# A change to a kernel

A Trainium2 kernel in raw Bass. Each change is traced through the code before it is run; then its result is given, and at the end why.

## The inputs

From the reference program:

~~~python
kernel_name = 'mk_vit_tower_cls_d1_tok_img1024_r4_d35e48'
~~~

The reference program's inputs, by name, type and shape:

~~~text
x: float32 [4, 512, 256, 4]
cls_tok: float32 [1, 1, 256]
L0_tok_W0: float32 [512, 256]
L0_tok_W1: float32 [512, 256]
L0_tok_Wo: float32 [256, 512]
L0_attn_Wq1: float32 [256, 256]
L0_attn_Wq2: float32 [256, 256]
L0_attn_Wk1: float32 [256, 256]
L0_attn_Wk2: float32 [256, 256]
L0_attn_Wv: float32 [256, 512]
L0_attn_Wc: float32 [512, 256]
L0_attn_lq1: float32 [16, 16]
L0_attn_lk1: float32 [16, 16]
L0_attn_lq2: float32 [16, 16]
L0_attn_lk2: float32 [16, 16]
L0_ffn_router_w: float32 [64, 256]
L0_ffn_correction_bias: float32 [64]
L0_ffn_up_w: float32 [64, 256, 128]
L0_ffn_down_w: float32 [64, 128, 256]
L0_ffn_shared_up_w: float32 [256, 512]
L0_ffn_shared_down_w: float32 [512, 256]
~~~

## The kernel

This version passes the check below. Parts that the changes do not touch are left out, as marked.

~~~python
from contextlib import ExitStack
import math
import concourse.bass as bass
from concourse import mybir
ALU = mybir.AluOpType
ACT = mybir.ActivationFunctionType
F32 = mybir.dt.float32
BF16 = mybir.dt.bfloat16
F32R = mybir.dt.float32r
AX_X = mybir.AxisListType.X
LN_EPS = 1e-05
LAMBDA_INIT = 0.8 - 0.6 * math.exp(-0.3 * (2 - 1))
ROUTE_SCALE = 2.5
MASKED = -1.0e30
def wait(eng, sem, value):
    if not (isinstance(value, int) and value <= 0):
        eng.wait_ge(sem, value)
def vit_layer(nc, x, cls_tok, W0, W1, Wo, Wq1, Wq2, Wk1, Wk2, Wv, Wc, lq1, lk1, lq2, lk2,
              router_w, correction_bias, up_w, down_w, shared_up_w, shared_down_w, out):
    B, S, D, E = x.shape
    P = 128
    T = S + 1
# ... lines 23 to 25 left out
    H = lq1.shape[0]
    HS = lq1.shape[1]
    VD = 2 * HS
    HG = P // (2 * HS)
    NG = H // HG
    XT = S // P
    NQ = S // P
    NR = NQ + 1
    rn = [P] * NQ + [T - S]
    N = B * T
# ... lines 36 to 38 left out
    I = up_w.shape[2]
# ... lines 40 to 51 left out
    with ExitStack() as ctx:
        def sb(name, shape, dt=F32):
            return ctx.enter_context(nc.sbuf_tensor(name, shape, dt))
        def sem(name):
            return ctx.enter_context(nc.semaphore(name))
        ps = ctx.enter_context(nc.psum_tensor("ps", [P, 8, 512], F32))
        TC = 3 * HS
        ident = sb("ident", [P, P])
        identb = sb("identb", [P, P], BF16)
        causal = sb("causal", [P, P], BF16)
# ... lines 62 to 71 left out
        unused = sb("unused", [P, 1])
        lam_in = sb("lam_in", [P, 4, H, HS])
        lam_s = sb("lam_s", [P, 2, H])
        neg_lam = sb("neg_lam", [P, H])
        lam_diag = sb("lam_diag", [H, H])
        neg_lam_col = sb("neg_lam_col", [H, 1])
        w0t = sb("w0t", [P, DC, DE])
        w1t = sb("w1t", [P, DC, DE])
        wot = sb("wot", [P, EC, D])
        wq = sb("wq", [P, DC, NG * P])
        wk = sb("wk", [P, DC, NG * P])
        wv = sb("wv", [P, DC, H * VD])
        wc = sb("wc", [P, H * VD // P, D])
        xraw = sb("xraw", [P, XT, D * E])
        xt_tok = sb("xt_tok", [P, DC, S])
        gate = sb("gate", [P, 2, S // 2])
        hid_tok = sb("hid_tok", [P, EC, T])
        h = sb("h", [P, NR, D])
        st6 = sb("st6", [P, NR, 6])
        mv = sb("mv", [P, NR, 2])
        rs = sb("rs", [P, NR])
        xh = sb("xh", [P, 2, D])
        xt = sb("xt", [P, DC, T])
        qs = sb("qs", [P, 2, NG, T + 1], F32R)
        ks = sb("ks", [P, 2, NG, T + 1], F32R)
        q4 = sb("q4", [P, 2, S], F32R)
        k4 = sb("k4", [P, 2, S], F32R)
        v = sb("v", [P, NR, H * VD])
        po = [P * i * (i + 1) // 2 for i in range(NQ + 1)]
        pr = sb("pr", [P, 2, 2, po[NQ]])
        negm = sb("negm", [P, 2, NQ, 2])
        lsum = sb("lsum", [P, 2, 2, NQ])
        rc = sb("rc", [P, 2, 2, NQ])
        coef = sb("coef", [P, 2, NQ])
        att_t = sb("att_t", [P, po[NQ]])
        yraw = sb("yraw", [P, HG * NQ, VD])
        ytail = sb("ytail", [1, H, VD])
        y = sb("y", [P, HG * NQ, VD])
        ysum = sb("ysum", [P, 2, HG * NQ])
        ysq = sb("ysq", [P, HG * NQ, VD])
        yrs = sb("yrs", [P, HG * NQ])
        yn = sb("yn", [P, NR, H * VD])
        yt = sb("yt", [P, H * VD // P, P])
        o = sb("o", [P, NR, D])
        pt = sb("pt", [TC, T])
        pt2 = sb("pt2", [H, T])
        negt = sb("negt", [TC, 1])
        lt = sb("lt", [TC, 1])
        lt2 = sb("lt2", [H, 1])
        rt = sb("rt", [H, 2])
        ct = sb("ct", [H, 1])
        att_tail = sb("att_tail", [P, NR * H])
        tm = sb("tm", [H, H * VD])
        names = """consts_in wtok_in wattn_in x_in pool_const dve_const setup lam_exp wt_ps wt_even wt_odd
            x_ps x_sb gu_ps gate_sb hid_sb to_ps h_sb st_sb mv_sb veps_sb rs_sb xh_sb xht_ps xht_sb
            qk_ps hi_sb lo_sb qkt_ps qkt_hi qkt_lo qblk_sb v_ps v_sb rp_ps rpq_sb rpk_sb
            ts_ps tmax_sb texp_sb tcopy_sb tstep tatt_sb tt_ps tt_sb tv_ps tm_sb ty_ps ty_sb
            s_ps max_sb exp_sb coef_sb att_sb att_ps attt_even attt_odd pv_ps y_sb
            nstep yc_sb ysq_sb yvar_sb yrs_sb yrs_scaled yn_sb yt_ps yt_sb pc_ps pc_sb h_out o_out""".split()
        sems = {n: sem(n) for n in names}
        (consts_in, wtok_in, wattn_in, x_in, pool_const, dve_const, setup, lam_exp, wt_ps, wt_even, wt_odd,
         x_ps, x_sb, gu_ps, gate_sb, hid_sb, to_ps, h_sb, st_sb, mv_sb, veps_sb, rs_sb, xh_sb, xht_ps, xht_sb,
         qk_ps, hi_sb, lo_sb, qkt_ps, qkt_hi, qkt_lo, qblk_sb, v_ps, v_sb, rp_ps, rpq_sb, rpk_sb,
         ts_ps, tmax_sb, texp_sb, tcopy_sb, tstep, tatt_sb, tt_ps, tt_sb, tv_ps, tm_sb, ty_ps, ty_sb,
         s_ps, max_sb, exp_sb, coef_sb, att_sb, att_ps, attt_even, attt_odd, pv_ps, y_sb,
# ... lines 137 to 140 left out
        BG = 7
        SLOTS = H * NQ
# ... lines 143 to 145 left out
        last_slot = SLOTS - 1 + L_PV
        V_ORDER = (0, NQ, 1, 2, 3)
        NORM_Y = 3
        flat = pr[:, :, :, :].rearrange("p a b n -> p (a b n)")
# ... lines 150 to 153 left out
        for raw, dst in ((w0_raw, w0t), (w1_raw, w1t)):
# ... lines 155 to 163 left out
        def schedule(first, last):
# ... lines 165 to 169 left out
            for sl in range(SLOTS):
# ... lines 171 to 179 left out
            for i in V_ORDER:
                place("v", i, 0)
            for i in range(NR):
                place("yt", i, -1, 2 * NORM_Y)
                place("pc", i, -1)
            for kind in ("tt", "tv", "ty"):
                place(kind, 0, 0)
            for kind, i in token_pieces():
                if kind == "xh" and i == 0:
                    place(kind, i, 1, free[0] + 2 * NQ)
                else:
                    place(kind, i, 1)
            for j in range(2 * NG):
                place("qk", j, 1, 2 * (NQ * (HG * (j // 2 + 1) - 1) - 1))
            if not last:
                at[2 * SLOTS].append(("rp", 0, 1))
                at[2 * SLOTS + 2].append(("rp", 1, 1))
            return at
        prologue = ([(k, i, 0) for k, i in token_pieces()] + [("qk", j, 0) for j in range(2 * NG)]
                    + [("rp", 0, 0), ("rp", 1, 0)])
        plan = schedule(False, False)
        slot_of = {piece: k // 2 for k, at_k in enumerate(plan) for piece in at_k}
# ... lines 202 to 207 stand in the diff
                    "v": (v_sb, t * NR + (i + 1)), "tt": (tt_sb, t + 1), "tv": (tm_sb, t + 1), "ty": (ty_sb, t + 1),
                    "rp": ((rpq_sb, rpk_sb)[i % 2], t * H + (i // 2 + 1)),
                    "yt": (yt_sb, t * NR + (i + 1)), "pc": (pc_sb, t * NR + (i + 1))}[kind]
        block = ctx.enter_context(nc.Block())
        def load_x(sp, b):
            sp.dma_start(xraw[:, :, :], x[b].rearrange("(t p) d e -> p t (d e)", p=P)).then_inc(x_in, 16)
        @block.sync
        def _(sp):
            load_x(sp, 0)
            sp.dma_start(w0_raw, W0.rearrange("(c p) d -> p c d", p=P)).then_inc(wtok_in, 16)
            sp.dma_start(w1_raw, W1.rearrange("(c p) d -> p c d", p=P)).then_inc(wtok_in, 16)
            sp.dma_start(wo_raw, Wo.rearrange("(c p) d -> p c d", p=P)).then_inc(wtok_in, 16)
            for k, w in enumerate((lq1, lk1, lq2, lk2)):
                sp.dma_start(lam_in[:, k, :, :], w.partition_broadcast(P)).then_inc(consts_in, 16)
            sp.dma_start(cls_row[0:1, :], cls_tok.rearrange("a b d -> (a b) d")).then_inc(consts_in, 16)
            for w, dst in (((Wq1, Wq2), wq), ((Wk1, Wk2), wk)):
                for m in range(2):
                    for c in range(DC):
                        sp.dma_start(dst[:, c, :].rearrange("p (j m k) -> p j m k", m=2, k=HS)[:, :, m, :],
                                     w[m][c * P:(c + 1) * P, :].rearrange("p (j k) -> p j k", k=HS)
                                     ).then_inc(wattn_in, 16)
            sp.dma_start(wv[:, :, :], Wv.rearrange("(c p) d -> p c d", p=P)).then_inc(wattn_in, 16)
            sp.dma_start(wc[:, :, :], Wc.rearrange("(c p) d -> p c d", p=P)).then_inc(wattn_in, 16)
            def store(b, ready, src, dst, done):
                for i in range(NR):
                    sp.wait_ge(ready, b * NR + (i + 1))
                    sp.dma_start(dst[bass.ds(b * T + P * i, rn[i]), :], src[0:rn[i], i, :]).then_inc(done, 16)
# ... lines 235 to 240 left out
            with sp.Fori(1, B - 2) as b:
# ... lines 242 to 245 left out
            store(B - 3, pc_sb, o, o_dram, o_out)
            store(B - 1, h_sb, h, h_dram, h_out)
            store(B - 2, pc_sb, o, o_dram, o_out)
            store(B - 1, pc_sb, o, o_dram, o_out)
            sp.wait_ge(h_out, 16 * NR * B)
            sp.wait_ge(o_out, 16 * NR * B)
        @block.gpsimd
        def _(pool):
            nc.gpsimd.memset(ident[:, :], 0.0).then_inc(pool_const, 1)
            nc.gpsimd.memset(causal[:, :], 0.0).then_inc(pool_const, 1)
# ... lines 256 to 263 left out
            nc.gpsimd.affine_select(out=causal[:, :], in_=causal[:, :], compare_op=ALU.is_ge, fill=MASKED,
# ... lines 265 to 271 left out
            nc.gpsimd.tensor_copy(identb[:, :], ident[:, :]).then_inc(pool_const, 1)
# ... lines 273 to 277 left out
                nc.gpsimd.tensor_tensor(rs[:, :], rs[:, :], neg_half[:, 0:NR], ALU.pow).then_inc(rs_sb, 1)
            def head_scale(b, k):
                m = 1 if k == 0 else P
                pool.wait_ge(yc_sb, b * NN + (k + 1))
                nc.gpsimd.tensor_tensor(ysq[0:m, :, :], y[0:m, :, :], y[0:m, :, :], ALU.mult).then_inc(ysq_sb, 1)
                pool.wait_ge(yvar_sb, b * NN + (k + 1))
                nc.gpsimd.tensor_tensor(yrs[0:m, :], ysum[0:m, 1, :], neg_half[0:m, :], ALU.pow).then_inc(yrs_sb, 1)
            def batch(b, first, last):
                if not first:
                    head_scale(b - 1, NG)
                todo = [(centre_slot[k], k) for k in range(NG)]
                if not last:
                    todo.append((slot_of[("to", NR - 1, 1)], None))
                for _, k in sorted(todo, key=lambda e: e[0]):
                    if k is None:
                        norm_scale(b + 1)
                    else:
                        head_scale(b, k)
            norm_scale(0)
            batch(0, True, False)
            with pool.Fori(1, B - 1) as b:
                batch(b, False, False)
            batch(B - 1, False, True)
            head_scale(B - 1, NG)
        @block.scalar
        def _(act):
            act.wait_ge(dve_const, 5)
            nc.scalar.activation(lam_s[:, :, :], lam_s[:, :, :], ACT.Exp).then_inc(lam_exp, 1)
            for n, (_, dst) in enumerate(wt_jobs):
                if n % 2 == 0:
                    act.wait_ge(wt_ps, n + 1)
                    nc.scalar.copy(dst, ps[:, n % 8, 0:P]).then_inc(wt_even, 1)
            def piece(kind, i, t, bank):
                src = ps[:, bank, :]
                if kind == "x":
                    act.wait_ge(x_ps, t * DC + (i + 1))
                    wait(act, gu_ps, t * GU)
                    nc.scalar.copy(xt_tok[:, i, :], src).then_inc(x_sb, 1)
                elif kind == "gu":
                    act.wait_ge(gu_ps, t * GU + (i + 1))
                    wait(act, hid_sb, t * GU + max(i - 1, 0))
                    nc.scalar.activation(gate[:, i % 2, :], src[:, 0:S // 2], ACT.Relu).then_inc(gate_sb, 1)
                elif kind == "xh":
                    act.wait_ge(xht_ps, t * NR + (i + 1))
                    wait(act, v_ps, t * NR)
                    nc.scalar.copy(xt[:, :, P * i:P * i + rn[i]],
                                   src[:, 0:DC * rn[i]].rearrange("p (c n) -> p c n", c=DC)).then_inc(xht_sb, 1)
                elif kind == "qk":
                    g = i // 2
                    act.wait_ge(qk_ps, t * (2 * NG) + (i + 1))
                    wait(act, rp_ps, t * (2 * H) - 2 * H + 2 * HG * (g + 1))
                    dst = (qs, ks)[i % 2]
                    nc.scalar.activation(dst[:, 0, g, 0:S], src, ACT.Copy, scale=(HS ** -0.5, 1.0)[i % 2]
                                         ).then_inc(hi_sb, 1)
                elif kind == "qkt":
                    act.wait_ge(qkt_ps, t + 1)
                    wait(act, ts_ps, t)
                    nc.scalar.activation(qs[:, 0, :, S:T].rearrange("p g n -> p (g n)"), src[:, 0:NG], ACT.Copy,
                                         scale=HS ** -0.5)
                    nc.scalar.activation(ks[:, 0, :, S:T].rearrange("p g n -> p (g n)"), src[:, NG:2 * NG], ACT.Copy
                                         ).then_inc(qkt_hi, 1)
                elif kind == "v":
                    m = rn[i]
                    act.wait_ge(v_ps, t * NR + (V_ORDER.index(i) + 1))
                    wait(act, pv_ps, t * SLOTS)
                    wait(act, tv_ps, t)
                    nc.scalar.copy(v[0:m, i, :], src[0:m, :]).then_inc(v_sb, 1)
                elif kind == "rp" and i % 2 == 0:
                    n = i // 2
                    act.wait_ge(rp_ps, t * (2 * H) + (i + 1))
                    wait(act, s_ps, t * SLOTS + NQ * (n - 1))
                    nc.scalar.copy(q4[:, n % 2, :], src).then_inc(rpq_sb, 1)
                elif kind == "yt":
                    act.wait_ge(yt_ps, t * NR + (i + 1))
                    nc.scalar.copy(yt[:, :, 0:rn[i]],
                                   src[:, 0:H * VD // P * rn[i]].rearrange("p (c n) -> p c n", n=rn[i])
                                   ).then_inc(yt_sb, 1)
                elif kind == "pc":
                    act.wait_ge(pc_ps, t * NR + (i + 1))
                    nc.scalar.copy(o[0:rn[i], i, :], src[0:rn[i], 0:D]).then_inc(pc_sb, 1)
            def tail_exp(b):
                act.wait_ge(tmax_sb, b + 1)
                wait(act, tatt_sb, b)
                nc.scalar.activation(pt[:, :], ps[0:TC, 0:2, :].rearrange("p k n -> p (k n)")[:, 0:T], ACT.Exp,
                                     bias=negt[:, 0:1], accum_out=lt[:, 0:1]).then_inc(texp_sb, 1)
                act.wait_ge(texp_sb, b + 1)
                wait(act, tt_ps, b)
                nc.scalar.copy(pt2[:, :], pt[2 * HS:3 * HS, :])
                nc.scalar.copy(lt2[:, :], lt[2 * HS:3 * HS, :]).then_inc(tcopy_sb, 1)
            def batch(b, first, last):
                at = schedule(first, last)
                for s in range(last_slot + 1):
                    c = s - L_TURN - 1
                    if c >= 0 and c < SLOTS and c % 2 == 1:
                        i = c % NQ
                        act.wait_ge(att_ps, b * SLOTS + (c + 1))
# ... lines 374 to 380 stand in the diff
                        n, i = divmod(s, NQ)
                        nk = P * (i + 1)
# ... lines 383 to 396 stand in the diff
            batch(0, True, False)
            with act.Fori(1, B - 1) as b:
                batch(b, False, False)
            batch(B - 1, False, True)
            for k in range(2 * NR):
                piece(("yt", "pc")[k % 2], k // 2, B - 1, BG)
        @block.vector
        def _(dve):
            nc.vector.memset(mv[:, :, :], 1.0).then_inc(dve_const, 1)
            nc.vector.memset(hid_tok[:, :, 0:1], 0.0).then_inc(dve_const, 1)
            nc.vector.memset(sel[:, :, :, :, :].bitcast(F32), 0.0).then_inc(setup, 1)
            nc.vector.memset(blk[:, :, :], 0.0).then_inc(setup, 1)
            nc.vector.memset(qblk[:, :, :].bitcast(F32), 0.0).then_inc(setup, 1)
            nc.vector.memset(qs[:, :, :, T:T + 1].bitcast(F32), 0.0).then_inc(dve_const, 1)
            nc.vector.memset(ks[:, :, :, T:T + 1].bitcast(F32), 0.0).then_inc(dve_const, 1)
            dve.wait_ge(consts_in, 5 * 16)
            nc.vector.tensor_tensor(lam_in[:, 0:2, :, :], lam_in[:, 0:4:2, :, :], lam_in[:, 1:4:2, :, :], ALU.mult
                                    ).then_inc(setup, 1)
            dve.wait_ge(setup, 4)
            nc.vector.tensor_reduce(lam_s[:, :, :], lam_in[:, 0:2, :, :], AX_X, ALU.add).then_inc(dve_const, 1)
            dve.wait_ge(pool_const, 13)
            nc.vector.tensor_reduce(which[:, :, :], ident[:, :].rearrange("p (j m d) -> p j m d", m=2, d=HS), AX_X,
                                    ALU.add).then_inc(setup, 1)
            for qk, places in enumerate((((0, 1), (2, 3)), ((0, 2), (1, 3)))):
                for part in range(2):
                    for j in range(HG):
                        for c in places[part]:
                            cp = nc.vector.tensor_copy(
                                sel[:, qk, part, j, :].rearrange("p (m c d) -> p m c d", m=2, d=HS)[:, :, c, :],
                                ident[:, 2 * HS * j:2 * HS * (j + 1)].rearrange("p (m d) -> p m d", m=2))
            cp.then_inc(setup, 1)
            dve.wait_ge(setup, 6)
            for g in range(NG):
                for m in range(2):
                    cp = nc.vector.tensor_copy(blk[:, g, 2 * HS * m + HG * g:2 * HS * m + HG * (g + 1)],
                                               which[:, :, m])
            cp.then_inc(setup, 1)
# ... lines 434 to 440 left out
            nc.vector.tensor_reduce(neg_lam_col[:, :], lam_diag[:, :], AX_X, ALU.add).then_inc(setup, 1)
            for n, (_, dst) in enumerate(wt_jobs):
                if n % 2 == 1:
                    dve.wait_ge(wt_ps, n + 1)
                    nc.vector.tensor_copy(dst, ps[:, n % 8, 0:P]).then_inc(wt_odd, 1)
            dve.wait_ge(setup, 11)
            def piece(kind, i, t, bank):
                src = ps[:, bank, :]
                if kind == "gu":
# ... lines 450 to 452 left out
                    nc.vector.tensor_tensor(hid_tok[:, c, 1 + S // 2 * half:1 + S // 2 * (half + 1)], gate[:, i % 2, :],
                                            src[:, S // 2:S], ALU.mult).then_inc(hid_sb, 1)
                elif kind == "to":
# ... lines 456 to 458 left out
                    nc.vector.tensor_copy(h[0:m, i, :], src[0:m, 0:D]).then_inc(h_sb, 1)
# ... lines 460 to 466 left out
                elif kind == "qk":
# ... lines 468 to 470 left out
                    nc.vector.scalar_tensor_tensor(out=dst[:, 1, g, 0:S], in0=src, scalar=(HS ** -0.5, 1.0)[i % 2],
                                                   in1=dst[:, 0, g, 0:S].bitcast(F32), op0=ALU.mult,
                                                   op1=ALU.subtract).then_inc(lo_sb, 1)
                elif kind == "qkt":
                    dve.wait_ge(qkt_hi, t + 1)
                    for dst, a, sc in ((qs, 0, HS ** -0.5), (ks, NG, 1.0)):
                        lo = nc.vector.scalar_tensor_tensor(
                            out=dst[:, 1, :, S:T].rearrange("p g n -> p (g n)"), in0=src[:, a:a + NG], scalar=sc,
                            in1=dst[:, 0, :, S:T].bitcast(F32).rearrange("p g n -> p (g n)"), op0=ALU.mult,
# ... lines 480 to 482 left out
                    for part in range(2):
                        for g in range(NG):
                            q = nc.vector.tensor_scalar(qblk[:, part, TC * g:TC * (g + 1)], blk[:, g, :],
                                                        qs[:, part, g, S:T].bitcast(F32), None, ALU.mult)
                    q.then_inc(qblk_sb, 1)
                elif kind == "rp" and i % 2 == 1:
                    n = i // 2
                    dve.wait_ge(rp_ps, t * (2 * H) + (i + 1))
                    wait(dve, s_ps, t * SLOTS + NQ * (n - 1))
                    nc.vector.tensor_copy(k4[:, n % 2, :], src).then_inc(rpk_sb, 1)
                elif kind == "tt":
                    dve.wait_ge(tt_ps, t + 1)
                    nc.vector.tensor_copy(att_tail[:, 0:NQ * H], src[:, 0:NQ * H])
                    nc.vector.tensor_copy(att_tail[0:1, NQ * H:NR * H], src[0:1, NQ * H:NR * H]).then_inc(tt_sb, 1)
                elif kind == "tv":
                    dve.wait_ge(tv_ps, t + 1)
                    nc.vector.tensor_tensor(tm[:, :], own_head[:, :], src[0:H, :], ALU.mult).then_inc(tm_sb, 1)
                elif kind == "ty":
                    dve.wait_ge(ty_ps, t + 1)
                    nc.vector.tensor_copy(ytail[:, :, :].rearrange("p h d -> p (h d)"), src[0:1, :]
# ... lines 503 to 509 left out
            def tail_max(b):
                dve.wait_ge(ts_ps, b + 1)
                nc.vector.tensor_reduce(negt[:, :], ps[0:TC, 0:2, :].rearrange("p k n -> p (k n)")[:, 0:T], AX_X,
                                        ALU.max, negate=True).then_inc(tmax_sb, 1)
# ... lines 514 to 524 left out
            def coefs(b, n):
                dve.wait_ge(exp_sb, b * SLOTS + NQ * (n + 1))
# ... lines 527 to 532 left out
            def take_y(b, n):
                dve.wait_ge(pv_ps, b * SLOTS + NQ * (n + 1))
                nc.vector.tensor_tensor(yraw[:, NQ * (n % HG):NQ * (n % HG + 1), :],
                                        ps[:, YB, 0:NQ * VD].rearrange("p (i d) -> p i d", d=VD),
                                        rc[:, n % 2, 0, :].unsqueeze(2).to_broadcast([P, NQ, VD]), ALU.mult
                                        ).then_inc(y_sb, 1)
            def centre(b, k):
# ... lines 540 to 545 left out
                src = yraw if k else ytail
                nc.vector.tensor_reduce(ysum[0:m, 0, :], src[0:m, :, :], AX_X, ALU.add).then_inc(nstep, 1)
# ... lines 548 to 550 left out
                nc.vector.tensor_tensor(y[0:m, :, :], src[0:m, :, :],
                                        ysum[0:m, 0, :].unsqueeze(2).to_broadcast([m, HG * NQ, VD]), ALU.subtract
                                        ).then_inc(yc_sb, 1)
            def spread(b, k):
# ... lines 555 to 557 left out
                nc.vector.tensor_reduce(ysum[0:m, 1, :], ysq[0:m, :, :], AX_X, ALU.add).then_inc(nstep, 1)
# ... lines 559 to 566 left out
                dve.wait_ge(yrs_scaled, b * NN + (k + 1))
                if k == 0:
                    wait(dve, yt_ps, b * NR)
                    nc.vector.tensor_tensor(yn[0:1, NQ, :].rearrange("p (h d) -> p h d", d=VD), y[0:1, :, :],
                                            yrs[0:1, :].unsqueeze(2).to_broadcast([1, HG * NQ, VD]), ALU.mult
                                            ).then_inc(yn_sb, 1)
                    return
                for j in range(HG):
                    hd = HG * (k - 1) + j
                    last = nc.vector.tensor_tensor(
                        yn[:, 0:NQ, VD * hd:VD * (hd + 1)], y[:, NQ * j:NQ * (j + 1), :],
                        yrs[:, NQ * j:NQ * (j + 1)].unsqueeze(2).to_broadcast([P, NQ, VD]), ALU.mult)
                last.then_inc(yn_sb, 1)
            def batch(b, first, last):
                at = schedule(first, last)
                for s in range(last_slot + 1):
                    c = s - L_TURN - 1
                    if c >= 0 and c < SLOTS and c % 2 == 0:
                        i = c % NQ
                        dve.wait_ge(att_ps, b * SLOTS + (c + 1))
                        wait(dve, pv_ps, b * SLOTS + max(c - NQ + 1, 0))
                        nc.vector.tensor_copy(att_t[:, po[i]:po[i + 1]], ps[:, TP, 0:P * (i + 1)]
                                              ).then_inc(attt_even, 1)
# ... lines 590 to 599 stand in the diff
                        if i == 0:
                            coefs(b, n)
                        cut = slice(po[i], po[i + 1])
                        nc.vector.scalar_tensor_tensor(out=pr[:, n % 2, 0, cut], in0=pr[:, n % 2, 1, cut],
                                                       scalar=coef[:, n % 2, i:i + 1], in1=pr[:, n % 2, 0, cut],
                                                       op0=ALU.mult, op1=ALU.add).then_inc(att_sb, 1)
                    if not last:
                        if s == SLOTS:
                            tail_max(b + 1)
# ... lines 609 to 615 stand in the diff
                        for i in range(NR):
                            if norm_rows[i] == s:
                                normalise(b + 1, i)
                    if not first:
                        if s == 0:
                            centre(b - 1, NG)
                        if s == 1:
                            spread(b - 1, NG)
                        if s == NORM_Y - 1:
                            scale_y(b - 1, NG)
                    for k in range(NG):
                        if s == centre_slot[k]:
                            centre(b, k)
                        if s == centre_slot[k] + 1:
                            spread(b, k)
                        if s == centre_slot[k] + 3:
                            scale_y(b, k)
            for k, (kind, i, t) in enumerate(prologue):
                if kind == "xh":
                    normalise(t, i)
                piece(kind, i, t, k % 4)
            tail_max(0)
            tail_combine(0)
            batch(0, True, False)
            with dve.Fori(1, B - 1) as b:
                batch(b, False, False)
            batch(B - 1, False, True)
            centre(B - 1, NG)
            spread(B - 1, NG)
            scale_y(B - 1, NG)
        @block.tensor
        def _(pe):
            pe.wait_ge(pool_const, 13)
            pe.wait_ge(wtok_in, 3 * 16)
            pe.wait_ge(dve_const, 5)
            for n, (raw, _) in enumerate(wt_jobs):
                if n >= 8:
                    pe.wait_ge(wt_even if n % 2 == 0 else wt_odd, n // 2 - 3)
                nc.tensor.transpose(ps[:, n % 8, 0:P], raw, ident[:, :]).then_inc(wt_ps, 1)
            pe.wait_ge(wt_even, len(wt_jobs) // 2)
            pe.wait_ge(wt_odd, len(wt_jobs) // 2)
            pe.wait_ge(consts_in, 5 * 16)
            pe.wait_ge(setup, 7)
            def take_waits(dst):
                nc.tensor.matmul(dst[0:32, 0:2], ident[:, 0:32], ident[:, 0:2], start=True, stop=True)
            def piece(kind, i, t, bank):
                dst = ps[:, bank, :]
                if kind == "x":
                    pe.wait_ge(x_in, t * 16 + 16)
                    for q in range(XT):
                        xv = xraw[:, q, :].rearrange("p (d e) -> p d e", e=E)[:, i * P:(i + 1) * P, 0]
                        last = nc.tensor.transpose(dst[:, q * P:(q + 1) * P], xv, ident[:, :])
                    last.then_inc(x_ps, 1)
                elif kind == "gu":
                    c, half = divmod(i, 2)
                    cols = slice(S // 2 * half, S // 2 * (half + 1))
                    pe.wait_ge(x_sb, t * DC + DC)
                    for k, w in enumerate((w0t, w1t)):
                        for d in range(DC):
                            last = nc.tensor.matmul(dst[:, S // 2 * k:S // 2 * (k + 1)], w[:, d, c * P:(c + 1) * P],
                                                    xt_tok[:, d, cols], start=(d == 0), stop=(d == DC - 1))
# ... lines 677 to 696 left out
                elif kind == "qk":
# ... lines 698 to 700 left out
                    for d in range(DC):
                        last = nc.tensor.matmul(dst, w[:, d, g * P:(g + 1) * P], xt[:, d, 0:S],
                                                start=(d == 0), stop=(d == DC - 1))
                    last.then_inc(qk_ps, 1)
                elif kind == "qkt":
                    pe.wait_ge(xht_sb, t * NR + NR)
                    for j in range(2 * NG):
                        w, g = ((wq, wk)[j // NG], j % NG)
                        for d in range(DC):
                            last = nc.tensor.matmul(dst[:, j:j + 1], w[:, d, g * P:(g + 1) * P], xt[:, d, S:T],
# ... lines 711 to 718 left out
                elif kind == "rp":
                    n, qk = divmod(i, 2)
                    g, j = divmod(n, HG)
                    src = (qs, ks)[qk]
                    pe.wait_ge(lo_sb, t * (2 * NG) + (2 * g + qk + 1))
                    for part in range(2):
                        last = nc.tensor.matmul(dst, sel[:, qk, part, j, :], src[:, part, g, 0:S],
# ... lines 726 to 745 left out
                elif kind == "yt":
                    m = rn[i]
                    pe.wait_ge(yn_sb, t * NN + NN)
                    if m < P:
                        take_waits(dst)
                    for c in range(H * VD // P):
                        last = nc.tensor.transpose(dst[:, c * m:(c + 1) * m], yn[0:m, i, c * P:(c + 1) * P],
                                                   ident[0:m, 0:m])
                    last.then_inc(yt_ps, 1)
                elif kind == "pc":
                    m = rn[i]
                    pe.wait_ge(yt_sb, t * NR + (i + 1))
                    for c in range(H * VD // P):
                        last = nc.tensor.matmul(dst[0:m, 0:D], yt[:, c, 0:m], wc[:, c, :],
                                                start=(c == 0), stop=(c == H * VD // P - 1))
                    last.then_inc(pc_ps, 1)
            def tail_scores(b):
                wait(pe, exp_sb, b * SLOTS)
                pe.wait_ge(qblk_sb, b + 1)
                pe.wait_ge(lo_sb, b * (2 * NG) + 2 * NG)
                for a, z, bank in ((0, S, 0), (S, T + 1, 1)):
                    for g in range(NG):
                        for k in range(4):
                            last = nc.tensor.matmul(ps[:, bank, 0:z - a], qblk[:, k // 2, TC * g:TC * g + P],
# ... lines 770 to 775 stand in the diff
                if s >= 2:
                    pe.wait_ge(exp_sb, b * SLOTS + (s - 1))
                else:
                    pe.wait_ge(texp_sb, b + 1)
# ... lines 780 to 793 stand in the diff
                pe.wait_ge(att_sb, b * SLOTS + (c + 1))
                wait(pe, attt_even if c % 2 == 0 else attt_odd, b * (SLOTS // 2) + c // 2)
                for j in range(i + 1):
                    last = nc.tensor.transpose(ps[:, TP + c % 2, P * j:P * (j + 1)],
                                               pr[:, n % 2, 0, po[i] + P * j:po[i] + P * (j + 1)], ident[:, :])
                last.then_inc(att_ps, 1)
            def values(b, c):
                n, i = divmod(c, NQ)
                pe.wait_ge(attt_even if c % 2 == 0 else attt_odd, b * (SLOTS // 2) + (c // 2 + 1))
                if c == 0:
                    pe.wait_ge(v_sb, b * NR + NR)
                if i == 0:
                    wait(pe, y_sb, b * H + n)
                for j in range(i + 1):
# ... lines 808 to 820 stand in the diff
                for s in range(last_slot + 1):
                    if s < SLOTS:
                        scores(b, s)
# ... lines 824 to 836 stand in the diff
                    s2, v2 = left(k2, i2, t2)
                    pe.wait_ge(s2, v2)
                if kind == "qkt" and k:
                    pe.wait_ge(wattn_in, (2 * 2 * DC + 2) * 16)
                piece(kind, i, t, k % 4)
            for k2, i2, t2 in prologue[-4:]:
                s2, v2 = left(k2, i2, t2)
                pe.wait_ge(s2, v2)
            tail_scores(0)
# ... lines 846 to 857 stand in the diff
        def sem(name):
            return ctx.enter_context(nc.semaphore(name))
        ps = ctx.enter_context(nc.psum_tensor("ps2", [P, 8, 512], F32))
        ident = sb("ident2", [P, P])
        half = sb("half", [P, NT])
        zeros = sb("zeros", [P, DC * I + D])
        lower = sb("lower", [P, G, G])
        bias = sb("bias", [P, NX])
        rw_raw = sb("rw_raw", [P, D])
        rw_t = sb("rw_t", [P, DC, NX])
        acc = sb("acc", [P, NT, D])
        oacc = sb("oacc", [P, NT, D])
        st6 = sb("st62", [P, NT, 6])
        mv = sb("mv2", [P, NT, 2])
        rs = sb("rs2", [P, NT])
        x2 = sb("x2", [P, 2, D])
        x2t = sb("x2t", [P, DC, N])
        score = sb("score", [P, NT, NX])
        sfc = sb("sfc", [P, NT, NX])
        eq = sb("eq", [P, NT, NX])
        rest = sb("rest", [P, NT, NX])
        g1 = sb("g1", [P, NT, G])
# ... lines 880 to 886 left out
        UPW = slice(0, DC * I)
        DNW = slice(DC * I, WC)
# ... lines 889 to 940 left out
        def _(sp):
# ... lines 942 to 944 left out
            for k, (a, z) in enumerate(chunks):
                for src, dst in ((h_dram, acc), (o_dram, oacc)):
                    sp.dma_start(dst[:, a:z, :], src[P * a:P * z, :].rearrange("(t p) d -> p t d", p=P)
                                 ).then_inc(h2_in[k], 16)
            if full < NT:
                for src, dst in ((h_dram, acc), (o_dram, oacc)):
                    sp.dma_start(dst[0:tn[full], full, :], src[P * full:N, :]).then_inc(h2_in[4], 16)
# ... lines 952 to 982 left out
        def _(pool):
# ... lines 984 to 1015 left out
            for t in range(NT):
                cols = slice(P * t, P * t + tn[t])
# ... lines 1018 to 1039 left out
        def _(act):
            act.wait_ge(rw_ps, 1)
            nc.scalar.copy(rw_t[:, :, :], ps[:, 7, 0:DC * NX].rearrange("p (c n) -> p c n", c=DC)).then_inc(rw_sb, 1)
            for t in range(NT):
                n = tn[t]
                act.wait_ge(x2_ps, t + 1)
                nc.scalar.copy(x2t[:, :, P * t:P * t + n],
                               ps[:, UP + t % 2, 0:DC * n].rearrange("p (c n) -> p c n", c=DC))
                nc.scalar.copy(x2h[:, :, P * t:P * t + n],
                               ps[:, UP + t % 2, 0:DC * n].rearrange("p (c n) -> p c n", c=DC)).then_inc(x2h_sb, 1)
            for t in range(NT):
                act.wait_ge(logit_ps, t + 1)
                act.wait_ge(clear_sb, 2)
                nc.scalar.activation(score[0:tn[t], t, :], ps[0:tn[t], LG + t % 2, 0:NX], ACT.Exp, scale=-1.0
                                     ).then_inc(sig_sb, 1)
            def expert(n, k):
# ... lines 1056 to 1059 left out
                def high(u):
                    act.wait_ge(sq_sb, n * NU + (u + 1))
                    nc.scalar.copy(hid_h[:, k, u0[u]:u0[u + 1]], hid[:, k, u0[u]:u0[u + 1]]).then_inc(hidh_sb, 1)
                for u in range(NU):
                    act.wait_ge(up_ps, n * NU + (u + 1))
                    wait(act, sq_sb, n * NU + max(u - 1, 0))
                    nc.scalar.activation(r[:, u % 2, 0:u0[u + 1] - u0[u]], ps[:, UP + u, 0:u0[u + 1] - u0[u]], ACT.Relu
# ... lines 1067 to 1088 left out
        def _(dve):
# ... lines 1090 to 1126 left out
            def group_scores():
# ... lines 1128 to 1134 left out
                link(nc.vector.tensor_reduce(g1[:, :, :], grp, AX_X, ALU.max))
                link(nc.vector.tensor_tensor(eqg, grp, over(g1[:, :, :], GE), ALU.is_equal))
                link(nc.vector.tensor_reduce(gc[:, :, :], eqg, AX_X, ALU.add))
# ... lines 1138 to 1141 left out
                link(nc.vector.tensor_reduce(g2[:, :, :], resg, AX_X, ALU.max))
# ... lines 1143 to 1146 left out
            def pick_groups():
# ... lines 1148 to 1153 left out
                link(nc.vector.tensor_reduce(gc[:, :, :], eqg, AX_X, ALU.add))
# ... lines 1155 to 1157 left out
            def pick_experts():
# ... lines 1159 to 1166 left out
                link(nc.vector.tensor_reduce(wsum[:, :], eq[:, :, :], AX_X, ALU.add))
# ... lines 1168 to 1173 left out
            def low(n, k):
                for u in range(NU):
                    cols = slice(u0[u], u0[u + 1])
# ... lines 1177 to 1179 left out
            def add(n, k):
                for q in range(NP):
                    dve.wait_ge(down_ps, n * NP + (q + 1))
                    for t in range(2 * q, min(2 * q + 2, NT)):
                        m = tn[t]
                        w = 1.0 if k is None else cur[0:m, k, t:t + 1]
                        last = nc.vector.scalar_tensor_tensor(
                            out=acc[0:m, t, :], in0=ps[0:m, DN + q % 3, D * (t % 2):D * (t % 2 + 1)], scalar=w,
# ... lines 1188 to 1218 left out
        def _(pe):
            pe.wait_ge(pool_c2, 5)
            pe.wait_ge(w_in, 2 * 16)
            for c in range(DC):
                last = nc.tensor.transpose(ps[:, 7, c * NX:(c + 1) * NX], rw_raw[0:NX, c * P:(c + 1) * P],
                                           ident[0:NX, 0:NX])
            last.then_inc(rw_ps, 1)
            for t in range(NT):
# ... lines 1227 to 1230 left out
                for c in range(DC):
                    last = nc.tensor.transpose(ps[:, UP + t % 2, c * n:(c + 1) * n], x2[0:n, t % 2, c * P:(c + 1) * P],
# ... lines 1233 to 1236 left out
            for t in range(NT):
# ... lines 1238 to 1240 left out
                for c in range(DC):
                    last = nc.tensor.matmul(ps[0:n, LG + t % 2, 0:NX], x2t[:, c, P * t:P * t + n], rw_t[:, c, :],
# ... lines 1243 to 1249 left out
            def up(n, slot):
                pe.wait_ge(upl_sb, n + 1)
                for u in range(NU):
                    cols = slice(u0[u], u0[u + 1])
# ... lines 1254 to 1258 left out
                    for c in range(DC):
                        w = slice(I * c, I * (c + 1))
                        pairs += [(wh[:, slot, w], x2h[:, c, cols]), (wh[:, slot, w], x2l[:, c, cols]),
                                  (wl[:, slot, w], x2h[:, c, cols])]
                    products(ps[:, UP + u, 0:u0[u + 1] - u0[u]], pairs).then_inc(up_ps, 1)
            def down(n, k, slot):
                w = DNW
                pe.wait_ge(downl_sb, n + 1)
                for q in range(NP):
# ... lines 1268 to 1272 left out
                    for t in range(2 * q, min(2 * q + 2, NT)):
                        rows = slice(P * t, P * (t + 1))
                        pe.wait_ge(hidl_sb, n * NU + (upto[t] + 1))
                        last = products(ps[:, DN + q % 3, D * (t % 2):D * (t % 2 + 1)],
                                        [(hid_h[:, k, rows], wh[:, slot, w]), (hid_h[:, k, rows], wl[:, slot, w]),
                                         (hid_l[:, k, rows], wh[:, slot, w])])
# ... lines 1279 to 1319 left out
~~~

## The check

Each version is built for the chip and then run in the instruction-level simulator with its race detector on. The run must end, and the outputs must be finite and agree with the reference within bounds. A version can fail by a data race, a semaphore race, a deadlock, NaN or inf, wrong values, a read of memory that it has not written, or a refusal by the build. The simulator fills memory that was never written with NaN and refuses most reads of bytes that still belong to an earlier tile.

## Change 1, to the kernel above

~~~diff
--- before.py
+++ after.py
@@ -202,6 +202,13 @@
         last_piece = [piece for at_k in plan for piece in at_k][-1]
         centre_slot = [slot_of[("ty", 0, 0)] + 1] + [NQ * HG * k + L_PV for k in range(1, NG)]
         norm_rows = [slot_of[("xh", i, 1)] - 1 for i in range(NR)]
+        def bank_of(k):
+            return {(0, 1): 1, (1, 1): 3}.get((k // 2 % NQ, k % 2), BG) if k < 2 * SLOTS else BG
+        def score_view(i):
+            nk, k = P * (i + 1), 2 * (i % 2)
+            if 2 * nk <= 512:
+                return ps[:, k, :].rearrange("p (m n) -> p m n", m=2)[:, :, 0:nk]
+            return ps[:, k:k + 2, 0:nk]
         def left(kind, i, t):
             return {"x": (x_sb, t * DC + (i + 1)), "gu": (hid_sb, t * GU + (i + 1)), "to": (h_sb, t * NR + (i + 1)),
                     "xh": (xht_sb, t * NR + (i + 1)), "qk": (lo_sb, t * (2 * NG) + (i + 1)), "qkt": (qkt_lo, t + 1),
@@ -374,7 +381,7 @@
                         wait(act, pv_ps, b * SLOTS + max(c - NQ + 1, 0))
                         nc.scalar.copy(att_t[:, po[i]:po[i + 1]], ps[:, TP + 1, 0:P * (i + 1)]).then_inc(attt_odd, 1)
                     for kind, i, dt in at[2 * s]:
-                        piece(kind, i, b + dt, BG)
+                        piece(kind, i, b + dt, bank_of(2 * s))
                     if s == SLOTS // 2 and not first:
                         act.wait_ge(o_out, b * (NR * 16))
                     if s < SLOTS:
@@ -383,14 +390,14 @@
                         act.wait_ge(max_sb, b * SLOTS + (s + 1))
                         wait(act, att_ps, b * SLOTS + (s - 2 * NQ + 1 if n >= 2 else 0))
                         for m in range(2):
-                            e = nc.scalar.activation(pr[:, n % 2, m, po[i]:po[i] + nk], ps[:, 2 * (s % 2) + m, 0:nk],
+                            e = nc.scalar.activation(pr[:, n % 2, m, po[i]:po[i] + nk], score_view(i)[:, m, :],
                                                      ACT.Exp, bias=negm[:, n % 2, i, m:m + 1],
                                                      accum_out=lsum[:, n % 2, m, i:i + 1])
                         e.then_inc(exp_sb, 1)
                     if s == SLOTS + 1 and not last:
                         tail_exp(b + 1)
                     for kind, i, dt in at[2 * s + 1]:
-                        piece(kind, i, b + dt, BG)
+                        piece(kind, i, b + dt, bank_of(2 * s + 1))
             for k, (kind, i, t) in enumerate(prologue):
                 piece(kind, i, t, k % 4)
             tail_exp(0)
@@ -590,10 +597,10 @@
                     if s < SLOTS:
                         n, i = divmod(s, NQ)
                         dve.wait_ge(s_ps, b * SLOTS + (s + 1))
-                        nc.vector.tensor_reduce(negm[:, n % 2, i, :], ps[:, 2 * (s % 2):2 * (s % 2) + 2, 0:P * (i + 1)],
-                                                AX_X, ALU.max, negate=True).then_inc(max_sb, 1)
+                        nc.vector.tensor_reduce(negm[:, n % 2, i, :], score_view(i), AX_X, ALU.max, negate=True
+                                                ).then_inc(max_sb, 1)
                     for kind, i, dt in at[2 * s]:
-                        piece(kind, i, b + dt, BG)
+                        piece(kind, i, b + dt, bank_of(2 * s))
                     c = s - L_ATT
                     if c >= 0 and c < SLOTS:
                         n, i = divmod(c, NQ)
@@ -609,7 +616,7 @@
                         if s == SLOTS + 2:
                             tail_combine(b + 1)
                     for kind, i, dt in at[2 * s + 1]:
-                        piece(kind, i, b + dt, BG)
+                        piece(kind, i, b + dt, bank_of(2 * s + 1))
                     if s >= L_PV + NQ - 1 and (s - L_PV) % NQ == NQ - 1:
                         take_y(b, (s - L_PV) // NQ)
                     if not last:
@@ -770,6 +777,13 @@
                                                     ks[:, k % 2, g, a:z], start=(g == 0 and k == 0),
                                                     stop=(g == NG - 1 and k == 3))
                 last.then_inc(ts_ps, 1)
+            before = {}
+            def bank_free(b, bank):
+                if before.get(bank) is not None:
+                    kind, i, dt = before[bank]
+                    ready, value = left(kind, V_ORDER.index(i) if kind == "v" else i, b + dt)
+                    pe.wait_ge(ready, value)
+                    before[bank] = None
             def scores(b, s):
                 n, i = divmod(s, NQ)
                 nk = P * (i + 1)
@@ -780,14 +794,13 @@
                 if i == 0:
                     pe.wait_ge(rpq_sb, b * H + (n + 1))
                     pe.wait_ge(rpk_sb, b * H + (n + 1))
+                bank_free(b, {2: 1, 3: 3}.get(i))
+                dst = score_view(i)
                 for m in range(2):
                     r = slice(4 * HS * m, 4 * HS * (m + 1))
-                    dst = ps[:, 2 * (s % 2) + m, 0:nk]
-                    nc.tensor.matmul(dst, q4[r, n % 2, P * i:P * (i + 1)], k4[r, n % 2, 0:nk],
-                                     start=True, stop=False, skip_group_check=True)
-                for m in range(2):
-                    last = nc.tensor.matmul(ps[:, 2 * (s % 2) + m, P * i:nk], identb[:, :], causal[:, :],
-                                            start=False, stop=True, skip_group_check=True)
+                    nc.tensor.matmul(dst[:, m, :], q4[r, n % 2, P * i:P * (i + 1)], k4[r, n % 2, 0:nk],
+                                     start=True, stop=False)
+                    last = nc.tensor.matmul(dst[:, m, P * i:nk], identb[:, :], causal[:, :], start=False, stop=True)
                 last.then_inc(s_ps, 1)
             def turn(b, c):
                 n, i = divmod(c, NQ)
@@ -808,13 +821,9 @@
                     last = nc.tensor.matmul(ps[:, YB, VD * i:VD * (i + 1)], att_t[:, po[i] + P * j:po[i] + P * (j + 1)],
                                             v[:, j, VD * n:VD * (n + 1)], start=(j == 0), stop=(j == i))
                 last.then_inc(pv_ps, 1)
-            before = [None]
-            def run(kind, i, b, dt, bank=BG):
-                if before[0] is not None:
-                    k2, i2, t2 = before[0]
-                    s2, v2 = left(k2, V_ORDER.index(i2) if k2 == "v" else i2, b + t2)
-                    pe.wait_ge(s2, v2)
-                before[0] = (kind, i, dt)
+            def run(kind, i, b, dt, bank):
+                bank_free(b, bank)
+                before[bank] = (kind, i, dt)
                 piece(kind, i, b + dt, bank)
             def batch(b, first, last):
                 at = schedule(first, last)
@@ -824,13 +833,13 @@
                     if s == SLOTS and not last:
                         tail_scores(b + 1)
                     for kind, i, dt in at[2 * s]:
-                        run(kind, i, b, dt)
+                        run(kind, i, b, dt, bank_of(2 * s))
                     if s >= L_PV:
                         values(b, s - L_PV)
                     if s >= L_TURN and s - L_TURN < SLOTS:
                         turn(b, s - L_TURN)
                     for kind, i, dt in at[2 * s + 1]:
-                        run(kind, i, b, dt)
+                        run(kind, i, b, dt, bank_of(2 * s + 1))
             for k, (kind, i, t) in enumerate(prologue):
                 if k >= 4:
                     k2, i2, t2 = prologue[k - 4]
@@ -846,12 +855,12 @@
             batch(0, True, False)
             kind, i, dt = last_piece
             with pe.Fori(1, B - 1) as b:
-                before[0] = (kind, i, dt - 1)
+                before[BG] = (kind, i, dt - 1)
                 batch(b, False, False)
-            before[0] = (kind, i, dt - 1)
+            before[BG] = (kind, i, dt - 1)
             batch(B - 1, False, True)
             for k in range(2 * NR):
-                run(("yt", "pc")[k % 2], k // 2, B - 1, 0)
+                run(("yt", "pc")[k % 2], k // 2, B - 1, 0, BG)
     with ExitStack() as ctx:
         def sb(name, shape, dt=F32):
             return ctx.enter_context(nc.sbuf_tensor(name, shape, dt))
~~~

### Trace

1. Hunks in order.
   - Set-up: adds `bank_of(k)` (bank 1, 3 or BG) and `score_view(i)` (banks 0 to 3).
   - ACT: pieces read `bank_of(...)`; exp reads `score_view(i)[:, m, :]`.
   - DVE: the max reads `score_view(i)`; pieces read `bank_of(...)`.
   - PE: `before` becomes a dict by bank, with a new `bank_free`. `scores` calls it, writes through `score_view`, issues the mask directly behind each product, and drops `skip_group_check=True`.
   - PE: `run` waits only for the previous piece of its own bank. Batch borders set `before[BG]`.

2. Sizes. `V_ORDER = (0, NQ, 1, 2, 3)` gives NQ = 4 and S = 512. The slices `4*HS*m` to `4*HS*(m+1)` over 128 rows give HS = 16, VD = 32, HG = 4. The 512-wide V row gives H = 16, so SLOTS = 64.
   - i=0: nk=128, 256 <= 512, bank 0, columns 0:128 and 256:384.
   - i=1: nk=256, 512 <= 512, bank 2, columns 0:256 and 256:512.
   - i=2: nk=384, banks 0 and 1.
   - i=3: nk=512, banks 2 and 3.
   Every matmul output stays within one bank. All three engines call the same function with the same i, and the max still gives two values into `negm[:, n % 2, i, :]`.

3. Do scores collide with earlier scores? Before `scores(b, s)`, PE waits `exp_sb >= b*64 + s - 1`, which covers slots 0 to s-2. Since NQ = 4 is even, s%2 equals i%2. Slot 2 (banks 0, 1) follows exp of slot 0, slot 3 follows exp of slot 1, and slot 62 follows exp of slot 60. Exp follows max through `max_sb`, so both readers are out. For slots 0 and 1 the wait is `texp_sb >= b+1`. The tail read banks 0 and 1, and `tail_scores` itself waited for all exps of the previous batch, so banks 2 and 3 are clear as well.

4. Two products now share a bank for i=0 and i=1. Does the second start clear anything still needed? The order is product m=0 (start), mask m=0 (no start), product m=1 (start), mask m=1. The PSUM page of the Trainium skill says a start clears the written-bits of the whole bank on the written quadrants, not the data. The m=0 mask has already been added when m=1 clears the bits. Mask m=1 finds the bits set by product m=1 on 384:512 for i=1 (256:384 for i=0) and adds. Values are right. With the old order (both products, then both masks) mask m=0 would have overwritten; the reordering avoids exactly that.

5. Row tiles: `q4[r, ...]` has 64 rows, 0:64 for m=0 and 64:128 for m=1, and both now write one bank. The PSUM page says two TensorE writes from different row tiles into one bank and quadrant collide. Is anything between them? Yes: `matmul(dst[:, m, P * i:nk], identb[:, :], causal[:, :])` uses all 128 rows. It shares row groups with each product, so the 64-row products are not neighbours. No direct pair of distinct row tiles remains in one bank. In the next slot the parity puts the scores in the other bank pair.

6. `skip_group_check` is dropped. For i=1 the start covers 256 columns and the stop covers the last 128; for i=3 it is 512 and 128. A check that tracks open groups per bank sees each closed before the next start. One that tracks them per column would see columns 0:P*i left open when DVE reads them. The Trainium skill does not say how such a check tracks this; on hardware stop has no effect. It stays as a residual risk.

7. Bank 1 for pieces. `bank_of(2s+1)` with s%4 == 0 gives 1, run by PE after `scores(b, s)`. The last score use of bank 1 is slot s-2 (i=2), and the wait at slot s, `exp_sb >= b*64 + s - 1`, covers it. At s=0 `texp_sb` covers the tail, and for batch 0 the prologue's last four pieces are waited before `tail_scores(0)`.
   Bank 3: s%4 == 1, last score use is slot s-2 (i=3), covered by the same wait. At s=1, slot 63 of the previous batch is covered by the tail's wait.

8. The other direction: `bank_free(b, {2: 1, 3: 3}.get(i))` comes before the products at i=2 and i=3. A piece in slot 4n is freed at 4n+2, one in 4n+1 at 4n+3. The last are slots 60 and 61, freed in 62 and 63, so `tail_scores` at s=64 finds bank 1 drained. For i=0 and i=1 the key is None and `before.get(None)` is None: no wait, and none is needed. From k = 128 on, `bank_of` returns BG, so no piece lands in banks 0 to 3 beside the tail.

9. Does the wait in `bank_free` name the last reader? `left` gives `lo_sb` for qk, `hid_sb` for gu, `qkt_lo` for qkt, `xht_sb` for xh, and `rpq_sb` or `rpk_sb` by parity. V uses `V_ORDER.index`, as before. Each names the final consumer; gu's DVE read and qk's second read are the later ones.

10. Fori state. Entries 1 and 3 are None at the end of every batch because slots 62 and 63 clear them. `before[BG] = (kind, i, dt - 1)` is the appended rp 1 piece, run at k = 130 in BG. It matches the last BG use at both loop entries and in the last batch. The epilogue passes BG, as do the ACT pieces there.

11. The serial wait between successive pieces is gone. Which data relied on it?
   - `yt` is one buffer: ACT copies after `yt_ps`, which PE raises behind the previous pc matmuls; matmuls complete in order.
   - pc waits `yt_sb`; gu waits `x_sb`; qkt waits `xht_sb`; rp waits `lo_sb`.
   - `gate` has two slots, and ACT waits `hid_sb >= t*GU + i - 1`.
   - ACT qk waits `rp_ps`; the q4 and k4 copies wait `s_ps`.
   - `att_tail` and `tm` are rewritten only after a later PE piece signals.
   The PE waits of to, xh, v, tt, tv and ty are left out and cannot be judged; every printed kind carries its own input wait.

12. Deadlock? PE at slot 4n+2 waits for a consumer in ACT or DVE slot 4n. Those need `s_ps` and `att_ps` values that PE raises in slots up to 4n, and the piece itself. Consumer waits such as `pv_ps >= t*SLOTS` for v, or `s_ps >= t*SLOTS + NQ*(n-1)` for rp, refer to earlier PE work. DVE's `take_y` comes after its pieces and needs only `values` of the same slot. No cycle appears.

13. Semaphore races: each piece counter still has one incrementing engine in program order. A later `bank_free` may wait for a value already passed, which is harmless for a greater-or-equal wait.

14. Weighing: the riskiest new access is a background piece in bank 1 or 3 beside the scores. It is closed on entry by `pe.wait_ge(exp_sb, b * SLOTS + (s - 1))` and on exit by `bank_free(b, {2: 1, 3: 3}.get(i))`. The main doubts are a refusal over the partly closed groups and the unseen piece waits. The forecast is a pass.

Verdict before the run: it passes the check (chance of passing: 78 in 100).

### Result

The version failed with a data race.

~~~text
PsumBankConflict: PSUM bank conflict (core 0): PE WRITE(ps) and the earlier PE WRITE(ps) both use PSUM bank 0, partitions 0-31, and nothing orders them: the earlier instruction is PE instruction #165 and engine PE is only synchronized with PE instructions through #164. PSUM collision: two Tensor Engine matmuls from different row tiles (stationary operands at SBUF partitions 0 and 64, tiling mode 64x128) write the same PSUM bank quadrant (partitions 0-127 and 0-127) without ordering. The PE array runs different row tiles of one tiling mode concurrently; on trn2 this is NRT error 1004 (PSUM_COLLISION) at 4 or more fp32 columns per matmul and silently wrong sums at 1-2 columns.
Prior Instruction I-4676 :  PE Matmult wait:S[rpk_sb]>=1 out=[dt.float32@ps_set:[[4096, 128], [1, 128]]] in=[dt.float32r@k4_set:[[1024, 64], [1, 128]], dt.float32r@q4_set:[[1024, 64], [1, 128]]] start_tensor_calc=True stop_tensor_calc=False tile_size=(64, 128) tile_position=(0, 0) 
Current Instruction I-4678 :  PE Matmult out=[dt.float32@ps_set+256:[[4096, 128], [1, 128]]] in=[dt.float32r@k4_set+65536:[[1024, 64], [1, 128]], dt.float32r@q4_set+65536:[[1024, 64], [1, 128]]] start_tensor_calc=True stop_tensor_calc=False tile_size=(64, 128) tile_position=(64, 0) 
~~~

## Trying a fix

The message names two PE products in bank 0: I-4676 (#165, stationary `q4` at partition 0) and I-4678 (`ps_set+256`, stationary at partition 64). PE is synchronized only through #164. They are slot 0's m=0 and m=1. For i=0 and i=1, `2 * nk` is 256 and 512, so `return ps[:, k, :].rearrange("p (m n) -> p m n", m=2)[:, :, 0:nk]` puts both row tiles into one bank; formerly each m had its own. Step 5 took the 128-row mask between them for an order, but no wait stands there. A repair must make PE wait for m=0's completion before product m=1 in both sharing slots. Separate banks would take back banks 1 and 3, freed for the pieces. `s_ps` counts whole slots, so a counter of its own is needed.

~~~diff
--- before.py
+++ after.py
@@ -203,4 +203,5 @@
         centre_slot = [slot_of[("ty", 0, 0)] + 1] + [NQ * HG * k + L_PV for k in range(1, NG)]
         norm_rows = [slot_of[("xh", i, 1)] - 1 for i in range(NR)]
+        row_ps = sems["row_ps"] = sem("row_ps")
         def bank_of(k):
             return {(0, 1): 1, (1, 1): 3}.get((k // 2 % NQ, k % 2), BG) if k < 2 * SLOTS else BG
@@ -802,4 +803,7 @@
                                      start=True, stop=False)
                     last = nc.tensor.matmul(dst[:, m, P * i:nk], identb[:, :], causal[:, :], start=False, stop=True)
+                    if m == 0 and 2 * nk <= 512:
+                        last.then_inc(row_ps, 1)
+                        pe.wait_ge(row_ps, b * (2 * H) + (2 * n + i + 1))
                 last.then_inc(s_ps, 1)
             def turn(b, c):
~~~

Mask m=0 follows its product, so its completion orders both before product m=1. Each head adds two increments, at i=0 and i=1, giving `2 * H` a batch and the value `2 * n + i + 1`. PE waits only for its own issued work, so no cycle arises. Later slots in the bank are already ordered through `exp_sb`. The main risk is that at i=1 the m=0 stop covers only half the started columns, now without `skip_group_check`. The likelier outcome is a pass. Chance of passing: 72 in 100.

The patched version passed the check.

The pass confirms that the wait on `row_ps` orders the products of the two row tiles and that the partly stopped groups pass in the simulator without `skip_group_check`; the patched version was not run on a chip. It cures the fault and keeps the packing. It gives up any overlap of mask m=0 with product m=1. "A repair must make PE wait" is too strict: products with no 64-row tiles would need no such wait.

## Why change 1 failed

The rule that decides is on the PSUM page of the Trainium skill: two TensorE writes from different row tiles of one tiling mode may not hit one bank and quadrant unordered. Before the change, `2 * (s % 2) + m` protected these lines by giving each half a bank of its own.

Chip: not run. The page measures such collisions between row tiles as error 1004 or wrong sums. Whether the full-height mask between the two products would have kept them apart in practice is not shown by these runs, so the harm there is unclear.

The trace in hindsight. Step 5 went wrong. It found the exact pair, 64 rows at 0 and at 64 into one bank, and closed it with "It shares row groups with each product, so the 64-row products are not neighbours." That a 128-row matmul in between counts as ordering was assumed. The PSUM page asks software to synchronise different row tiles, and between the two products the printed loop has no wait. `r = slice(4 * HS * m, 4 * HS * (m + 1))` beside the `2 * nk <= 512` branch was enough to leave the question open.

Step 14 then ranked the background pieces as the riskiest access and left this pair out of the doubts. Step 4's bit arithmetic concerns which values accumulate and holds, but it says nothing of concurrency. Step 6's doubt over the dropped `skip_group_check` did not matter: the patched version keeps `start=True, stop=False` without the flag and passes. Step 11 says too much in "every printed kind carries its own input wait": lines 698 to 700, at the head of PE's `qk` piece, are left out, so the print shows no input wait for it.

To carry over. When a change packs matmul outputs into one PSUM bank, compare the start partitions of their stationary operands. If these give different row tiles of one tiling mode and the outputs share a quadrant, do not count another matmul issued between them as the ordering. Wait for the earlier one's completion, or keep the outputs in separate banks.
